# Repartitioning the x and out transfers into batch groups of contiguous DRAM, with the gate spread over partitions by one-hot matmuls

A Trainium2 kernel in raw Bass, reviewed for correctness before it was run.

## The reference

~~~python
import numpy as np
import jax
import jax.numpy as jnp
def _softmax(x, axis=-1):
    return jax.nn.softmax(x, axis=axis)
def _gelu(x):
    return jax.nn.gelu(x, approximate=True)
def _silu(x):
    return jax.nn.silu(x)
def _sigmoid(x):
    return jax.nn.sigmoid(x)
def _layernorm(x, axis=-1, eps=1e-05):
    m = jnp.mean(x, axis=axis, keepdims=True)
    v = jnp.var(x, axis=axis, keepdims=True)
    return (x - m) / jnp.sqrt(v + eps)
def _scatter_add(tgt, idx, src, axis=0):
    return tgt.at[idx].add(src)
def _segment_sum(src, seg, n):
    return jax.ops.segment_sum(src, seg, n)
kernel_name = 'mk_cond_resid_d1_seqx_r2_acd5c4'
def setup_inputs(seed: int=0):
    np.random.seed(seed)
    _w = jnp.asarray
    def _rec_inputs():
        import jax
        import jax.numpy as jnp
        _rk = jax.random.key(seed)
        x = -0.000125 + 0.9999 * jax.random.normal(jax.random.fold_in(_rk, 1), (128, 128, 512), jnp.float32)
        _lenS = 128 - jax.random.randint(jax.random.fold_in(_rk, 7), (128,), 0, max(1, 128 // 4) + 1, jnp.int32)
        _lenS2 = 128 - jax.random.randint(jax.random.fold_in(_rk, 8), (128,), 0, max(1, 128 // 4) + 1, jnp.int32)
        cond_1024 = 0.00782532 + 1.00527 * jax.random.normal(jax.random.fold_in(_rk, 11), (128, 512), jnp.float32)
        return (x, cond_1024)
    x, cond_1024 = _rec_inputs()
    def _L0_cond_setup():
        import jax, jax.numpy as jnp
        import numpy as np
        INV_SQRT2 = 0.7071067811865476
        key = jax.random.key(seed)
        k1, k2, k3, k4 = jax.random.split(key, 4)
        B, N, d = (8, 2048, 512)
        scale = 1.0 / np.sqrt(d)
        return {'v': jax.random.normal(k1, (B, N, d), dtype=jnp.float32), 'q_pool': jax.random.normal(k2, (B, d), dtype=jnp.float32), 'W1': jax.random.normal(k3, (d, d), dtype=jnp.float32) * scale, 'b1': jnp.zeros((d,), dtype=jnp.float32), 'W2': jax.random.normal(k4, (d, d), dtype=jnp.float32) * scale, 'b2': jnp.zeros((d,), dtype=jnp.float32)}
    _L0_cond_all = _L0_cond_setup()
    _L0_cond_in = {k: v for k, v in _L0_cond_all.items() if k in ('W1', 'b1', 'W2', 'b2')}
    del _L0_cond_all
    return {'x': x, 'cond_1024': cond_1024, 'L0_cond_W1': _L0_cond_in['W1'], 'L0_cond_b1': _L0_cond_in['b1'], 'L0_cond_W2': _L0_cond_in['W2'], 'L0_cond_b2': _L0_cond_in['b2']}
def reference(x, cond_1024, L0_cond_W1, L0_cond_b1, L0_cond_W2, L0_cond_b2):
    import jax
    import jax.numpy as jnp
    def _L0_cond_ref(v, q_pool, W1, b1, W2, b2):
        import jax, jax.numpy as jnp
        import numpy as np
        INV_SQRT2 = 0.7071067811865476
        B, N, d = v.shape
        h = jax.nn.silu(q_pool @ W1.T + b1)
        gate = jax.nn.sigmoid(h @ W2.T + b2)[:, None, :]
        levels = int(np.log2(N))
        a = v
        details = []
        for _ in range(levels):
            e, o = (a[:, 0::2], a[:, 1::2])
            details.append((e - o) * INV_SQRT2)
            a = (e + o) * INV_SQRT2
        a = a * gate
        for dc in reversed(details):
            dc = dc * gate
            e = (a + dc) * INV_SQRT2
            o = (a - dc) * INV_SQRT2
            n = e.shape[1]
            a = jnp.stack([e, o], axis=2).reshape(B, 2 * n, d)
        return v + a
    x = x + _L0_cond_ref(x, cond_1024, L0_cond_W1, L0_cond_b1, L0_cond_W2, L0_cond_b2)
    return x
_drawn_inputs = setup_inputs
def setup_inputs(seed=0):
    import zlib
    import numpy as np
    out = dict(_drawn_inputs(seed))
    spreads = {'L0_cond_b1': (0.0, 0.8), 'L0_cond_b2': (0.0, 0.8)}
    factors = {}
    for name, (base, spread) in spreads.items():
        noise = np.random.default_rng([zlib.crc32(name.encode()), seed]).standard_normal(out[name].shape)
        drawn = base * np.exp(spread * noise) if base else spread * noise
        out[name] = jnp.asarray(drawn.astype(out[name].dtype))
    for name, factor in factors.items():
        out[name] = (out[name] * factor).astype(out[name].dtype)
    return out
~~~

## The kernel before

This version passed the check below.

~~~python
from contextlib import ExitStack
import concourse.bass as bass
from concourse import mybir
F32 = mybir.dt.float32
ALU = mybir.AluOpType
ACT = mybir.ActivationFunctionType
P = 128
STEPS = 32
SLOTS = 3
LAST_PIECES = 2
DMA_DONE = 16
def gated_residual_program(nc, x, cond, w1, b1, w2, b2, out):
    B, N, D = x.shape
    BLOCKS = D // P
    CHUNKS = N // STEPS
    PIECE = STEPS // LAST_PIECES
    assert B == P and D == BLOCKS * P and CHUNKS == SLOTS + 1 and N == CHUNKS * STEPS
    with ExitStack() as ctx:
        def sbuf(name, shape):
            return ctx.enter_context(nc.sbuf_tensor(name, shape, F32))
        def psum(name, shape):
            return ctx.enter_context(nc.psum_tensor(name, shape, F32))
        def sem(name):
            return ctx.enter_context(nc.semaphore(name))
        ring = sbuf("ring", [P, SLOTS, STEPS, D])
        identity = sbuf("identity", [P, P])
        ones_row = sbuf("ones_row", [1, P])
        b1_row = sbuf("b1_row", [1, D])
        b2_row = sbuf("b2_row", [1, D])
        factor = sbuf("factor", [P, D])
        SCRATCH = SLOTS - 1
        w1_rows = ring[:, SCRATCH, 0:4, :]
        w2_rows = ring[:, SCRATCH, 4:8, :]
        w1_t = ring[:, SCRATCH, 8:12, :]
        w2_t = ring[:, SCRATCH, 12:16, :]
        cond_rows = ring[:, SCRATCH, 16, :]
        cond_t = ring[:, SCRATCH, 17, :]
        hidden_sigmoid = ring[:, SCRATCH, 18, :]
        hidden = ring[:, SCRATCH, 19, :]
        turned = [psum(f"turned{c}", [P, D]) for c in range(BLOCKS)]
        turned_cond = psum("turned_cond", [P, D])
        hidden_sum = psum("hidden_sum", [P, D])
        gate_sum = psum("gate_sum", [P, D])
        cond_loaded, w1_loaded, w2_loaded = sem("cond_loaded"), sem("w1_loaded"), sem("w2_loaded")
        b1_loaded, b2_loaded = sem("b1_loaded"), sem("b2_loaded")
        zeros_set, identity_set, ones_set = sem("zeros_set"), sem("identity_set"), sem("ones_set")
        cond_turned, w1_turned, w2_turned = sem("cond_turned"), sem("w1_turned"), sem("w2_turned")
        cond_t_set, w1_t_set, w2_t_set = sem("cond_t_set"), sem("w1_t_set"), sem("w2_t_set")
        hidden_summed, sigmoid_set, hidden_set = sem("hidden_summed"), sem("sigmoid_set"), sem("hidden_set")
        gate_summed, gate_set, factor_set = sem("gate_summed"), sem("gate_set"), sem("factor_set")
        chunk_loaded = [sem(f"chunk_loaded{c}") for c in range(CHUNKS)]
        chunk_scaled = sem("chunk_scaled")
        chunk_stored = [sem(f"chunk_stored{c}") for c in range(CHUNKS)]
        last_stored = [sem(f"last_stored{h}") for h in range(1, LAST_PIECES)]
        block = ctx.enter_context(nc.Block())
        def steps(c):
            return slice(c * STEPS, (c + 1) * STEPS)
        def piece(c, h):
            return slice(c * STEPS + h * PIECE, c * STEPS + (h + 1) * PIECE)
        def in_slot(h):
            return slice(h * PIECE, (h + 1) * PIECE)
        def block_of(row, i):
            return row[:, i * P:(i + 1) * P]
        @block.sync
        def _(sp):
            sp.dma_start(w1_rows, w1.rearrange("(p t) k -> p t k", t=BLOCKS)).then_inc(w1_loaded, DMA_DONE)
            sp.dma_start(cond_rows, cond).then_inc(cond_loaded, DMA_DONE)
            sp.dma_start(w2_rows, w2.rearrange("(p m) k -> p m k", m=BLOCKS)).then_inc(w2_loaded, DMA_DONE)
            for c in range(SCRATCH):
                sp.dma_start(ring[:, c, :, :], x[:, steps(c), :]).then_inc(chunk_loaded[c], DMA_DONE)
            sp.wait_ge(gate_summed, 1)
            sp.dma_start(ring[:, SCRATCH, :, :], x[:, steps(SCRATCH), :]).then_inc(chunk_loaded[SCRATCH], DMA_DONE)
            sp.wait_ge(chunk_stored[0], DMA_DONE)
            sp.dma_start(ring[:, 0, :, :], x[:, steps(SLOTS), :]).then_inc(chunk_loaded[SLOTS], DMA_DONE)
        @block.gpsimd
        def _(pool):
            pool.memset(identity[:, :], 0.0).then_inc(zeros_set, 1)
            pool.memset(ones_row[:, :], 1.0).then_inc(ones_set, 1)
            pool.wait_ge(zeros_set, 1)
            pool.affine_select(out=identity[:, :], in_=identity[:, :], compare_op=ALU.not_equal, fill=1.0,
                               base=0, pattern=[[-1, P]], channel_multiplier=1).then_inc(identity_set, 1)
        @block.tensor
        def _(pe):
            pe.wait_ge(identity_set, 1)
            pe.wait_ge(w1_loaded, DMA_DONE)
            for c in range(BLOCKS):
                for t in range(BLOCKS):
                    last = pe.transpose(block_of(turned[c], t), block_of(w1_rows[:, t, :], c), identity[:, :])
                last.then_inc(w1_turned, 1)
            pe.wait_ge(cond_loaded, DMA_DONE)
            for c in range(BLOCKS):
                last = pe.transpose(block_of(turned_cond, c), block_of(cond_rows, c), identity[:, :])
            last.then_inc(cond_turned, 1)
            b1_strided = b1_row[:, :].rearrange("a (p t) -> a t p", t=BLOCKS)
            pe.wait_ge(ones_set, 1)
            pe.wait_ge(b1_loaded, DMA_DONE)
            pe.wait_ge(w1_t_set, BLOCKS)
            pe.wait_ge(cond_t_set, 1)
            for t in range(BLOCKS):
                pe.matmul(block_of(hidden_sum, t), b1_strided[:, t, :], ones_row[:, :], start=True, stop=False)
                for c in range(BLOCKS):
                    last = pe.matmul(block_of(hidden_sum, t), block_of(w1_t[:, c, :], t), block_of(cond_t, c),
                                     start=False, stop=(c == BLOCKS - 1))
            last.then_inc(hidden_summed, 1)
            pe.wait_ge(w2_loaded, DMA_DONE)
            w2_strided = w2_rows.rearrange("j m (p t) -> j m t p", t=BLOCKS)
            for t in range(BLOCKS):
                for m in range(BLOCKS):
                    last = pe.transpose(block_of(turned[t], m), w2_strided[:, m, t, :], identity[:, :])
                last.then_inc(w2_turned, 1)
            pe.wait_ge(b2_loaded, DMA_DONE)
            pe.matmul(gate_sum[:, :], ones_row[:, :], b2_row[:, :], start=True, stop=False)
            pe.wait_ge(hidden_set, 1)
            for t in range(BLOCKS):
                pe.wait_ge(w2_t_set, t + 1)
                last = pe.matmul(gate_sum[:, :], block_of(hidden, t), w2_t[:, t, :],
                                 start=False, stop=(t == BLOCKS - 1))
            last.then_inc(gate_summed, 1)
        @block.scalar
        def _(act):
            act.dma_start(b1_row[:, :], b1.rearrange("(a j) -> a j", a=1)).then_inc(b1_loaded, DMA_DONE)
            act.dma_start(b2_row[:, :], b2.rearrange("(a j) -> a j", a=1)).then_inc(b2_loaded, DMA_DONE)
            act.wait_ge(hidden_summed, 1)
            act.activation(hidden_sigmoid, hidden_sum[:, :], ACT.Sigmoid).then_inc(sigmoid_set, 1)
            act.wait_ge(gate_summed, 1)
            act.activation(factor[:, :], gate_sum[:, :], ACT.Sigmoid).then_inc(gate_set, 1)
            for c in range(CHUNKS - 1):
                act.wait_ge(chunk_scaled, c + 1)
                act.dma_start(out[:, steps(c), :], ring[:, c, :, :]).then_inc(chunk_stored[c], DMA_DONE)
            done = [chunk_stored[CHUNKS - 1]] + last_stored
            for h in range(LAST_PIECES):
                act.wait_ge(chunk_scaled, CHUNKS + h)
                act.dma_start(out[:, piece(CHUNKS - 1, h), :], ring[:, 0, in_slot(h), :]).then_inc(done[h], DMA_DONE)
            for c in range(CHUNKS):
                act.wait_ge(chunk_stored[c], DMA_DONE)
            for h in range(1, LAST_PIECES):
                act.wait_ge(last_stored[h - 1], DMA_DONE)
        @block.vector
        def _(dve):
            for c in range(BLOCKS):
                dve.wait_ge(w1_turned, c + 1)
                dve.tensor_copy(w1_t[:, c, :], turned[c][:, :]).then_inc(w1_t_set, 1)
            dve.wait_ge(cond_turned, 1)
            dve.tensor_copy(cond_t, turned_cond[:, :]).then_inc(cond_t_set, 1)
            dve.wait_ge(sigmoid_set, 1)
            dve.tensor_tensor(hidden, hidden_sum[:, :], hidden_sigmoid, ALU.mult).then_inc(hidden_set, 1)
            for t in range(BLOCKS):
                dve.wait_ge(w2_turned, t + 1)
                dve.tensor_copy(w2_t[:, t, :].rearrange("k (p m) -> k m p", m=BLOCKS),
                                turned[t][:, :].rearrange("k (m p) -> k m p", m=BLOCKS)).then_inc(w2_t_set, 1)
            dve.wait_ge(gate_set, 1)
            dve.tensor_scalar_add(factor[:, :], factor[:, :], 2.0).then_inc(factor_set, 1)
            dve.wait_ge(factor_set, 1)
            for c in range(CHUNKS - 1):
                dve.wait_ge(chunk_loaded[c], DMA_DONE)
                dve.tensor_tensor(ring[:, c, :, :], ring[:, c, :, :],
                                  factor[:, :].unsqueeze(1).to_broadcast([P, STEPS, D]),
                                  ALU.mult).then_inc(chunk_scaled, 1)
            dve.wait_ge(chunk_loaded[CHUNKS - 1], DMA_DONE)
            for h in range(LAST_PIECES):
                dve.tensor_tensor(ring[:, 0, in_slot(h), :], ring[:, 0, in_slot(h), :],
                                  factor[:, :].unsqueeze(1).to_broadcast([P, PIECE, D]),
                                  ALU.mult).then_inc(chunk_scaled, 1)
INPUTS = ["x", "cond_1024", "L0_cond_W1", "L0_cond_b1", "L0_cond_W2", "L0_cond_b2"]
def kernel(**inputs):
    import numpy as np
    import concourse.bacc as bacc
    from concourse.bass_utils import run_bass_kernel_spmd
    nc = bacc.Bacc("TRN2", target_bir_lowering=False, num_devices=1)
    arrays, args = {}, []
    for name in INPUTS:
        a = np.ascontiguousarray(inputs[name])
        arrays[f"in_{name}"] = a
        args.append(nc.dram_tensor(f"in_{name}", a.shape, mybir.dt.from_np(a.dtype), kind="ExternalInput").ap())
    out = nc.dram_tensor("out", inputs["x"].shape, F32, kind="ExternalOutput").ap()
    gated_residual_program(nc, *args, out)
    result = run_bass_kernel_spmd(nc, [arrays], core_ids=[0])
    return result.results[0]["out"]
~~~

## The change

Each 32-step chunk becomes one contiguous DRAM block: 32 batches with four partitions per batch, in place of a strided slice of all 128 batches. The per-batch gate must then be replicated onto the new partition layout. A one-hot `spread` matrix is built on the Pool engine, four matmuls copy each gate row to its four partitions, and a four-group `factor` holds gate + 2 for the multiplies.

~~~diff
--- before.py
+++ after.py
@@ -5,17 +5,21 @@
 ALU = mybir.AluOpType
 ACT = mybir.ActivationFunctionType
 P = 128
 STEPS = 32
+GROUPS = 4
 SLOTS = 3
 LAST_PIECES = 2
 DMA_DONE = 16
 def gated_residual_program(nc, x, cond, w1, b1, w2, b2, out):
     B, N, D = x.shape
     BLOCKS = D // P
     CHUNKS = N // STEPS
     PIECE = STEPS // LAST_PIECES
-    assert B == P and D == BLOCKS * P and CHUNKS == SLOTS + 1 and N == CHUNKS * STEPS
+    PER_GROUP = CHUNKS // GROUPS
+    assert B == P and D == BLOCKS * P and CHUNKS == SLOTS + 1 and N == CHUNKS * STEPS and GROUPS * PER_GROUP == CHUNKS
+    x_parts = x.rearrange("(g q) (h n) d -> g (q h) n d", g=GROUPS, h=GROUPS)
+    out_parts = out.rearrange("(g q) (h n) d -> g (q h) n d", g=GROUPS, h=GROUPS)
     with ExitStack() as ctx:
         def sbuf(name, shape):
             return ctx.enter_context(nc.sbuf_tensor(name, shape, F32))
         def psum(name, shape):
@@ -26,9 +30,9 @@
         identity = sbuf("identity", [P, P])
         ones_row = sbuf("ones_row", [1, P])
         b1_row = sbuf("b1_row", [1, D])
         b2_row = sbuf("b2_row", [1, D])
-        factor = sbuf("factor", [P, D])
+        factor = sbuf("factor", [P, GROUPS, D])
         SCRATCH = SLOTS - 1
         w1_rows = ring[:, SCRATCH, 0:4, :]
         w2_rows = ring[:, SCRATCH, 4:8, :]
         w1_t = ring[:, SCRATCH, 8:12, :]
@@ -36,29 +40,33 @@
         cond_rows = ring[:, SCRATCH, 16, :]
         cond_t = ring[:, SCRATCH, 17, :]
         hidden_sigmoid = ring[:, SCRATCH, 18, :]
         hidden = ring[:, SCRATCH, 19, :]
+        gate = ring[:, SCRATCH, 20, :]
+        spread = ring[:, SCRATCH, 21:21 + GROUPS, 0:P]
         turned = [psum(f"turned{c}", [P, D]) for c in range(BLOCKS)]
         turned_cond = psum("turned_cond", [P, D])
         hidden_sum = psum("hidden_sum", [P, D])
         gate_sum = psum("gate_sum", [P, D])
+        spread_gate = turned
         cond_loaded, w1_loaded, w2_loaded = sem("cond_loaded"), sem("w1_loaded"), sem("w2_loaded")
         b1_loaded, b2_loaded = sem("b1_loaded"), sem("b2_loaded")
         zeros_set, identity_set, ones_set = sem("zeros_set"), sem("identity_set"), sem("ones_set")
         cond_turned, w1_turned, w2_turned = sem("cond_turned"), sem("w1_turned"), sem("w2_turned")
         cond_t_set, w1_t_set, w2_t_set = sem("cond_t_set"), sem("w1_t_set"), sem("w2_t_set")
         hidden_summed, sigmoid_set, hidden_set = sem("hidden_summed"), sem("sigmoid_set"), sem("hidden_set")
-        gate_summed, gate_set, factor_set = sem("gate_summed"), sem("gate_set"), sem("factor_set")
+        ones_spread, lower_set, spread_set = sem("ones_spread"), sem("lower_set"), sem("spread_set")
+        gate_summed, gate_set = sem("gate_summed"), sem("gate_set")
+        gate_spread, factor_set = sem("gate_spread"), sem("factor_set")
         chunk_loaded = [sem(f"chunk_loaded{c}") for c in range(CHUNKS)]
         chunk_scaled = sem("chunk_scaled")
         chunk_stored = [sem(f"chunk_stored{c}") for c in range(CHUNKS)]
         last_stored = [sem(f"last_stored{h}") for h in range(1, LAST_PIECES)]
         block = ctx.enter_context(nc.Block())
-        def steps(c):
-            return slice(c * STEPS, (c + 1) * STEPS)
-        def piece(c, h):
-            return slice(c * STEPS + h * PIECE, c * STEPS + (h + 1) * PIECE)
-        def in_slot(h):
+        def chunk(parts, c):
+            r = c % PER_GROUP
+            return parts[c // PER_GROUP, :, r * STEPS:(r + 1) * STEPS, :]
+        def piece(h):
             return slice(h * PIECE, (h + 1) * PIECE)
         def block_of(row, i):
             return row[:, i * P:(i + 1) * P]
         @block.sync
@@ -66,20 +74,27 @@
             sp.dma_start(w1_rows, w1.rearrange("(p t) k -> p t k", t=BLOCKS)).then_inc(w1_loaded, DMA_DONE)
             sp.dma_start(cond_rows, cond).then_inc(cond_loaded, DMA_DONE)
             sp.dma_start(w2_rows, w2.rearrange("(p m) k -> p m k", m=BLOCKS)).then_inc(w2_loaded, DMA_DONE)
             for c in range(SCRATCH):
-                sp.dma_start(ring[:, c, :, :], x[:, steps(c), :]).then_inc(chunk_loaded[c], DMA_DONE)
-            sp.wait_ge(gate_summed, 1)
-            sp.dma_start(ring[:, SCRATCH, :, :], x[:, steps(SCRATCH), :]).then_inc(chunk_loaded[SCRATCH], DMA_DONE)
+                sp.dma_start(ring[:, c, :, :], chunk(x_parts, c)).then_inc(chunk_loaded[c], DMA_DONE)
+            sp.wait_ge(gate_spread, GROUPS)
+            sp.dma_start(ring[:, SCRATCH, :, :], chunk(x_parts, SCRATCH)).then_inc(chunk_loaded[SCRATCH], DMA_DONE)
             sp.wait_ge(chunk_stored[0], DMA_DONE)
-            sp.dma_start(ring[:, 0, :, :], x[:, steps(SLOTS), :]).then_inc(chunk_loaded[SLOTS], DMA_DONE)
+            sp.dma_start(ring[:, 0, :, :], chunk(x_parts, SLOTS)).then_inc(chunk_loaded[SLOTS], DMA_DONE)
         @block.gpsimd
         def _(pool):
             pool.memset(identity[:, :], 0.0).then_inc(zeros_set, 1)
             pool.memset(ones_row[:, :], 1.0).then_inc(ones_set, 1)
             pool.wait_ge(zeros_set, 1)
             pool.affine_select(out=identity[:, :], in_=identity[:, :], compare_op=ALU.not_equal, fill=1.0,
                                base=0, pattern=[[-1, P]], channel_multiplier=1).then_inc(identity_set, 1)
+            pool.memset(spread, 1.0).then_inc(ones_spread, 1)
+            pool.wait_ge(ones_spread, 1)
+            pool.affine_select(out=spread, in_=spread, compare_op=ALU.is_ge, fill=0.0, base=0,
+                               pattern=[[P, GROUPS], [1, P]], channel_multiplier=-GROUPS).then_inc(lower_set, 1)
+            pool.wait_ge(lower_set, 1)
+            pool.affine_select(out=spread, in_=spread, compare_op=ALU.is_ge, fill=0.0, base=GROUPS - 1,
+                               pattern=[[-P, GROUPS], [-1, P]], channel_multiplier=GROUPS).then_inc(spread_set, 1)
         @block.tensor
         def _(pe):
             pe.wait_ge(identity_set, 1)
             pe.wait_ge(w1_loaded, DMA_DONE)
@@ -115,23 +130,28 @@
                 pe.wait_ge(w2_t_set, t + 1)
                 last = pe.matmul(gate_sum[:, :], block_of(hidden, t), w2_t[:, t, :],
                                  start=False, stop=(t == BLOCKS - 1))
             last.then_inc(gate_summed, 1)
+            pe.wait_ge(spread_set, 1)
+            pe.wait_ge(gate_set, 1)
+            for g in range(GROUPS):
+                pe.matmul(spread_gate[g][:, :], spread[:, g, :], gate, start=True, stop=True).then_inc(gate_spread, 1)
         @block.scalar
         def _(act):
             act.dma_start(b1_row[:, :], b1.rearrange("(a j) -> a j", a=1)).then_inc(b1_loaded, DMA_DONE)
             act.dma_start(b2_row[:, :], b2.rearrange("(a j) -> a j", a=1)).then_inc(b2_loaded, DMA_DONE)
             act.wait_ge(hidden_summed, 1)
             act.activation(hidden_sigmoid, hidden_sum[:, :], ACT.Sigmoid).then_inc(sigmoid_set, 1)
             act.wait_ge(gate_summed, 1)
-            act.activation(factor[:, :], gate_sum[:, :], ACT.Sigmoid).then_inc(gate_set, 1)
+            act.activation(gate, gate_sum[:, :], ACT.Sigmoid).then_inc(gate_set, 1)
             for c in range(CHUNKS - 1):
                 act.wait_ge(chunk_scaled, c + 1)
-                act.dma_start(out[:, steps(c), :], ring[:, c, :, :]).then_inc(chunk_stored[c], DMA_DONE)
+                act.dma_start(chunk(out_parts, c), ring[:, c, :, :]).then_inc(chunk_stored[c], DMA_DONE)
             done = [chunk_stored[CHUNKS - 1]] + last_stored
             for h in range(LAST_PIECES):
                 act.wait_ge(chunk_scaled, CHUNKS + h)
-                act.dma_start(out[:, piece(CHUNKS - 1, h), :], ring[:, 0, in_slot(h), :]).then_inc(done[h], DMA_DONE)
+                act.dma_start(chunk(out_parts, CHUNKS - 1)[:, piece(h), :],
+                              ring[:, 0, piece(h), :]).then_inc(done[h], DMA_DONE)
             for c in range(CHUNKS):
                 act.wait_ge(chunk_stored[c], DMA_DONE)
             for h in range(1, LAST_PIECES):
                 act.wait_ge(last_stored[h - 1], DMA_DONE)
@@ -147,20 +167,21 @@
             for t in range(BLOCKS):
                 dve.wait_ge(w2_turned, t + 1)
                 dve.tensor_copy(w2_t[:, t, :].rearrange("k (p m) -> k m p", m=BLOCKS),
                                 turned[t][:, :].rearrange("k (m p) -> k m p", m=BLOCKS)).then_inc(w2_t_set, 1)
-            dve.wait_ge(gate_set, 1)
-            dve.tensor_scalar_add(factor[:, :], factor[:, :], 2.0).then_inc(factor_set, 1)
-            dve.wait_ge(factor_set, 1)
+            def steps_of(c, n):
+                return factor[:, c // PER_GROUP, :].unsqueeze(1).to_broadcast([P, n, D])
+            for g in range(GROUPS):
+                dve.wait_ge(gate_spread, g + 1)
+                dve.tensor_scalar_add(factor[:, g, :], spread_gate[g][:, :], 2.0).then_inc(factor_set, 1)
+            dve.wait_ge(factor_set, GROUPS)
             for c in range(CHUNKS - 1):
                 dve.wait_ge(chunk_loaded[c], DMA_DONE)
-                dve.tensor_tensor(ring[:, c, :, :], ring[:, c, :, :],
-                                  factor[:, :].unsqueeze(1).to_broadcast([P, STEPS, D]),
+                dve.tensor_tensor(ring[:, c, :, :], ring[:, c, :, :], steps_of(c, STEPS),
                                   ALU.mult).then_inc(chunk_scaled, 1)
             dve.wait_ge(chunk_loaded[CHUNKS - 1], DMA_DONE)
             for h in range(LAST_PIECES):
-                dve.tensor_tensor(ring[:, 0, in_slot(h), :], ring[:, 0, in_slot(h), :],
-                                  factor[:, :].unsqueeze(1).to_broadcast([P, PIECE, D]),
+                dve.tensor_tensor(ring[:, 0, piece(h), :], ring[:, 0, piece(h), :], steps_of(CHUNKS - 1, PIECE),
                                   ALU.mult).then_inc(chunk_scaled, 1)
 INPUTS = ["x", "cond_1024", "L0_cond_W1", "L0_cond_b1", "L0_cond_W2", "L0_cond_b2"]
 def kernel(**inputs):
     import numpy as np
~~~

## The check

The check is the build for the chip, then a run in the instruction-level simulator with its race detector on. The run must end, and the outputs must be finite and agree with the reference within bounds. The ways it can end:

A. it passes
B. a data race: two accesses to the same memory (SBUF, PSUM or DRAM) that nothing orders, a PSUM bank conflict among them
C. a semaphore race: a wait that different increments can meet, or an increment or clear that is not ordered with a wait and can change what the wait sees
D. deadlock or hang: instructions wait on each other for ever, whether the build finds the cycle, the simulator stops, or the run times out
E. NaN or inf turns up in an output or on the way
F. wrong values: finite, but they differ from the reference by more than the check allows
G. a read of memory that was never written or still holds another tile's data, or an access out of bounds
H. the build refuses the kernel: no space, an operand or instruction that the hardware rules do not allow, or a check of the builder such as low-precision accumulation
I. the chip stops the program with an error

## The review, before the run

**Layout of x and out.** With B = N = 128, the rearrange gives q = 32, h = 4, n = 32. The q stride is 65536 elements and the h stride 16384. Since 4 × 16384 = 65536, `(q h)` merges into one dimension of 128. Partition p of group g is batch 32g + p//4, steps (p%4)·32 onward. `PER_GROUP` is 1, so `chunk` takes group c, rows 0:32. Loads and stores use the same map, and the four groups cover the tensor once. The last chunk's pieces are rows 0:16 and 16:32 on both the DRAM side and the ring side.

**One-hot matrix.** The first `affine_select` keeps 128g + p − 4k >= 0 and the second keeps 3 − 128g − p + 4k >= 0. Together they leave k = 32g + p//4, which is the batch above. The identity build shows the convention: a true comparison keeps the input, a false one writes the fill. The pattern `[[P, GROUPS], [1, P]]` matches the [128, 4, 128] view. Memset and both selects are chained by `ones_spread` and `lower_set`, and `spread_set` follows the last select.

**Gate matmul.** The product `lhsT.T @ rhs` gives out[p, d] = gate[32g + p//4, d]. Output is [128, 512] fp32, one whole bank, and `start=True` overwrites it. `steps_of(c, n)` selects factor group c, and the last chunk selects group 3.

**Reused PSUM.** `spread_gate = turned`. DVE last reads those banks in the `w2_t` copies. PE has passed `pe.wait_ge(w2_t_set, t + 1)` up to 4 before the spread matmuls. DVE reads bank g only after `gate_spread` reaches g + 1, while PE writes later banks. Seven banks are in use, as before.

**Scratch slot.** `gate` is row 20 and `spread` is rows 21–24, columns 0:128. Earlier scratch occupies rows 0–19, so the early loads do not touch the new rows. The reload of slot 2 now waits on `sp.wait_ge(gate_spread, GROUPS)`. By then PE has waited on `spread_set`, `gate_set`, `hidden_set` and all of `w2_t_set`. Every Pool, ACT and DVE scratch access is therefore ordered before the overwrite. The old wait on `gate_summed` would have been too early; this one is not.

**Semaphores.** `gate_spread` receives four increments, all from PE in order. Its waits are 1 to 4 on DVE and 4 on SP. `factor_set` receives four from DVE and is awaited at 4 before any multiply. `gate_set` has one increment and one waiter, now PE. `chunk_scaled` still reaches 5, matching waits 1–3 and then 4–5. Each DMA has its own semaphore.

**Deadlock.** The chain is `gate_summed`, ACT, `gate_set`, PE, `gate_spread`, DVE and SP. Pool depends only on itself. The slot 0 reload waits on the first store, which needs only chunk 0 and the factors. There is no cycle.

**Space.** This deserves the least trust. Per partition, ring is 196608 bytes, factor 8192, identity 512, `ones_row` 512 and the two bias rows 4096: 209920 bytes. The Trainium skill's SBUF page gives 224 KiB less 16 KiB of descriptor scratch, or 212992. About 3 KiB remains, enough for small builder constants.

**Uninitialised reads.** `spread` is fully memset before the selects, `gate` is fully written, and all four factor groups are written before use.

**Operand rules.** `tensor_scalar_add` has one PSUM input and writes fp32 to SBUF. The multiplies start both inputs at partition 0. Pool touches SBUF only. DMA shapes agree at [128, 32, 512] and [128, 16, 512], with per-partition runs of the same lengths as before.

**Numerics.** The spread sum has one nonzero term per output, and the Haar round trip still reduces to x·(2 + gate).

A 92%, B 2%, C 1%, D 1%, E 0.5%, F 1%, G 0.5%, H 2%, I 0%.

Forecast: A

## The result

The version passed the check. It also gave the right result on a Trainium2 chip.

## Why

The change moves three things at once: which rows of x sit on which partition, what `factor` holds, and what lives in slot 2 of the ring. Each could have failed alone.

**Layout and one-hot matrix agree.** `x.rearrange("(g q) (h n) d -> g (q h) n d", g=GROUPS, h=GROUPS)` puts batch 32g + p//4 on partition p of group g. The two selects keep 128g + p − 4k >= 0 and 3 − 128g − p + 4k >= 0, so column p of group g has a single one, at k = 32g + p//4. The matmul with `gate` therefore delivers the gate of the batch that `chunk(x_parts, g)` loads.

A base of `GROUPS` instead of `GROUPS - 1` in the second select would leave two ones in columns where 128g + p is a positive multiple of 4. Those partitions would get the sum of two gates. Not run.

**Slot 2 is held long enough.** `gate` (row 20) and `spread` (rows 21 to 24) now live in the slot that chunk 2 will overwrite. SP reloads it only after `sp.wait_ge(gate_spread, GROUPS)`. The fourth increment comes from the last spread matmul. In PE's code, the waits on `hidden_set`, `w2_t_set`, `spread_set` and `gate_set` all stand before that matmul.

So the reads and writes of the scratch rows by Pool, ACT, DVE and PE are over. The Trainium skill's TensorE page says that matmuls start and end in program order, which covers the earlier matmuls too.

The old line, `sp.wait_ge(gate_summed, 1)`, sufficed when the sigmoid went to `factor`, outside the ring. Kept here, it would let the load run beside the write of `gate`, the spread matmuls and perhaps the Pool selects. Not run.

**The PSUM banks are free when reused.** `spread_gate = turned` makes PE write four banks that DVE had been copying from. The gate loop runs `pe.wait_ge(w2_t_set, t + 1)` up to 4, and the spread matmuls come after it. Each one fills its own bank with `start=True`, and DVE reads bank g after `dve.wait_ge(gate_spread, g + 1)`. Issuing the spread matmuls with their waits before that loop would have deadlocked, since ACT raises `gate_set` after `gate_summed`, which PE raises after the loop. Not run.

**Factors are complete before use.** Four adds raise `factor_set`, and `dve.wait_ge(factor_set, GROUPS)` stands before the first multiply. `steps_of` picks `c // PER_GROUP`, which equals c because `PER_GROUP` is 1.

**Space is tight but enough.** The named tensors take 209920 bytes per partition out of the 212992 that the review worked out. `gate` and `spread` hold 2048 bytes per partition each. As tensors of their own they would have brought the sum to 214016, which is over the limit; placing them in the scratch slot is what lets the larger `factor` fit. That variant was not run.

The evidence is one passing check and one right result on the chip. It does not show the error margin, any builder-made constants in SBUF, or whether the contiguous transfers are faster.

## On a chip

The check counts a PSUM bank conflict among the data races; the Trainium skill's PSUM page says that on a chip such a collision raises an error status and can give wrong data. For the use of the `turned` banks as `spread_gate` the code keeps PE and DVE apart with `gate_spread` and `w2_t_set`, and the run on a Trainium2 chip gave the right result.

## The review in hindsight

The forecast was right. Two steps decided it. The first derived the same index, 32g + p//4, separately from the rearrange and from the two selects, so layout and gate could not disagree.

The second followed the scratch slot's lifetime: "The old wait on `gate_summed` would have been too early; this one is not." It listed the waits that PE passes before the fourth `gate_spread` increment, which closes the new rows and the old ones together.

The space count gave its least trust to the right kind of place, since only about 3 KiB remains. It could have added that `gate` and `spread` as separate tensors would have gone over its limit. "Enough for small builder constants" rested on no line of the code; the build shows only that everything fitted.

## What to carry to other kernels

When a load or store is repartitioned, derive the index on each partition from the rearrange and, separately, from whatever produces the per-partition operand, and compare the two formulas. When new scratch is placed in a buffer that a later DMA overwrites, find the last reader and writer on each engine again and check that the DMA's wait covers them; a wait that fitted the old last reader may be too early. Where PSUM banks get a second use, look for the wait that the writing engine has already passed for the first use's reader.
